# A change to a kernel

A Trainium2 kernel in Tile for eight cores. Each change is traced through the code before it is run; then its result is given, and at the end why.

## The inputs

From the reference program:

~~~python
kernel_name = 'mk_prb_d1_jaxref_r4_4adf6a'
~~~

The reference program's inputs, by name, type and shape, before any split over the cores:

~~~text
L0_attn_x: bfloat16 [1, 2048, 512]
L0_attn_x_q: bfloat16 [1, 1, 512]
L0_attn_x_k: bfloat16 [1, 1, 512]
L0_attn_x_v: bfloat16 [1, 1, 512]
L0_attn_Wq: bfloat16 [512, 512]
L0_attn_Wk: bfloat16 [512, 512]
L0_attn_Wv: bfloat16 [512, 512]
L0_attn_emb0: bfloat16 [1, 1, 512]
L0_attn_emb1: bfloat16 [1, 1, 512]
L0_ffn_Wr: bfloat16 [64, 512]
L0_ffn_router_bias: bfloat16 [64]
L0_ffn_affinity: bfloat16 [64, 4]
L0_ffn_te_W1: bfloat16 [256, 512]
L0_ffn_te_b1: bfloat16 [256]
L0_ffn_te_W2: bfloat16 [4, 256]
L0_ffn_te_b2: bfloat16 [4]
L0_ffn_Wg: bfloat16 [64, 512, 128]
L0_ffn_Wu: bfloat16 [64, 512, 128]
L0_ffn_Wd: bfloat16 [64, 128, 512]
L0_ffn_Sg: bfloat16 [2, 512, 512]
L0_ffn_Su: bfloat16 [2, 512, 512]
L0_ffn_Sd: bfloat16 [2, 512, 512]
~~~

## The kernel

This version passes the check below. Parts that the changes do not touch are left out, as marked.

~~~python
import numpy as np
import ml_dtypes
import concourse.bass as bass
from concourse import mybir
from concourse.kernels.custom_comms.mesh import (
    tile_mesh_allgather_device,
    tile_mesh_alltoall_device,
)
BF = mybir.dt.bfloat16
F32 = mybir.dt.float32
I32 = mybir.dt.int32
U32 = mybir.dt.uint32
ALU = mybir.AluOpType
# ... lines 14 to 20 stand in the diff
TH = 0.001
def input_shard_spec():
    return {"L0_attn_x": (None, ("core_a", "core_b", "hbm"), None)}
def kernel(tc, ins, outs):
    nc = tc.nc
    x = ins["L0_attn_x"]
# ... lines 27 to 31 left out
    neg = np.where(p_[None, :] >= p_[:, None], 0.0, -30000.0)
    parts_b = [
        ("ident", np.eye(128)), ("ones", np.ones((128, 128))),
        ("ustr", (p_[:, None] < p_[None, :]).astype(np.float64)), ("neg", neg),
# ... lines 36 to 38 left out
    parts_f = [
        ("b1c", rows((e_ // 8) * 64 * 128 + (e_ % 8) * 128)), ("iotahi", rows((np.arange(8)[:, None] * 64 + np.arange(NT)[None, :]).reshape(-1))), ("dconst", rows((7 - e_ % 8) * 128)),
        ("tl1", np.concatenate([p_[:, None] + 1 + 128 * i for i in range(2) for j in range(4)], 1)),
        ("src256", rows(np.arange(8) * 256)), ("iotx", rows(np.arange(NX))),
        ("ones", np.ones((128, 128))),
    ]
    def build(parts, dt):
# ... lines 46 to 49 left out
        return off, np.concatenate([a for _, a in parts], 1).astype(dt)
# ... lines 51 to 57 left out
    ret_d = nc.dram_tensor("ret_d", [8 * CAP, 512], BF)
    xn_all_d = ret_d[0:T, :]
    rcv_d = nc.dram_tensor("rcv_d", [8 * CAP + 128, 512], BF)
    from contextlib import ExitStack
    with ExitStack() as st:
        cst = st.enter_context(tc.tile_pool(name="cst", bufs=1))
        wk = st.enter_context(tc.tile_pool(name="wk", bufs=2))
        ps = st.enter_context(tc.tile_pool(name="ps", bufs=1, space=bass.MemoryType.PSUM))
        def ps1(tag, shape, dt=F32):
            return ps.tile(list(shape), dt, tag=tag, bufs=2 if tag in "Sg" else 1, name="ps" + tag)
        def psS(shape=(128, 512), dt=F32):
            return ps1("S", shape, dt)
        turn = [0]
        def psR(shape=(128, 512), dt=F32):
            turn[0] += 1
            return ps1("Sg"[turn[0] % 2], shape, dt)
        ET = mybir.EngineType
        with tc.manual_schedule():
            def after(dma, ev):
                tc.add_manual_dep(getattr(dma, "ins", dma), getattr(ev, "ins", ev).name, mybir.DependencyInfo(mybir.DependencyClass.Sync, mybir.DependencyReason.DATA), reason="keep the DMA rings short")
            cbt = cst.tile(list(cb.shape), BF, name="cbt")
            cft = cst.tile(list(cf.shape), F32, name="cft")
            B = lambda n: cbt[:, offb[n][0]:offb[n][0] + offb[n][1]]
# ... lines 81 to 93 left out
            def load_wn(c):
                return nc.sync.dma_start(out=wn[c][:], in_=ins["L0_attn_W" + c][:, :].rearrange("(o p) d -> p o d", p=128))
# ... lines 96 to 107 left out
            kbt = cst.tile([65, T], BF, name="kbt")
            qb = cst.tile([65, T], BF, name="qb")
# ... lines 110 to 115 left out
            identb = B("ident")
# ... lines 117 to 159 left out
                    nc.tensor.matmul(pm[:, k:k + 1], xn[:, i, k * 128:(k + 1) * 128], B("ones")[:, 0:1], start=(i == 0), stop=(i == 1))
# ... lines 161 to 182 left out
            Sd = cst.tile([128, 2, 4, 512], BF, name="Sd")
            def load_w(w, h):
                nmn = ("Wg", "Wu")[w]
                return nc.sync.dma_start(out=WgS[:, w, h * 4:h * 4 + 4].rearrange("p e k f -> p e (k f)"), in_=ins["L0_ffn_" + nmn][bass.ds(pid * 8 + h * 4, 4), :, :].rearrange("e (p k) f -> p e (k f)", k=4))
            def load_d(h):
                return nc.sync.dma_start(out=WdS[:, h * 4:h * 4 + 4], in_=ins["L0_ffn_Wd"][bass.ds(pid * 8 + h * 4, 4), :, :].rearrange("e f d -> f e d"))
            def load_s(tl, nmn, i):
                return nc.sync.dma_start(out=tl[:, i], in_=ins["L0_ffn_" + nmn][i].rearrange("(k p) d -> p k d", p=128))
            tile_mesh_allgather_device(tc, xn_all_d, xn_own_d[:, :], replica_groups=ALL)
            xnT = cst.tile([128, 4, 257], BF, name="xnT")
# ... lines 193 to 204 left out
            def mixadd(ci):
                nc.vector.tensor_add(inT[:, ci, :, :], inT[:, ci, :, :], xnT[:, :, 1:257])
            wT = {c: cst.tile([128, 4, 512], BF, name=f"wT{c}") for c in "qkv"}
            def wtrans(c):
                for h in range(2):
                    ptw = psR((128, 2, 512), BF)
                    for k in range(2):
                        for o in range(4):
                            nc.tensor.transpose(ptw[:, k, o * 128:(o + 1) * 128], wn[c][:, o, (2 * h + k) * 128:(2 * h + k + 1) * 128], identb)
                    nc.scalar.copy(wT[c][:, 2 * h:2 * h + 2, :], ptw[:])
            pr = ps1("o", [128, 3, 64])
            for k in range(4):
                nc.tensor.matmul(pr[:, 2, :], B("ones"), WrT[:, k, :], start=(k == 0), stop=(k == 3))
# ... lines 218 to 222 left out
            Lraw = cst.tile([128, 2, 64], F32, name="Lraw")
# ... lines 224 to 230 left out
            bc2 = lambda ap: ap.unsqueeze(1).to_broadcast([128, 2, 64])
# ... lines 232 to 264 left out
            dom = cst.tile([128, 64], F32, name="dom")
# ... lines 266 to 268 left out
            qks = cst.tile([128, 8, 256], BF, name="qks")
            qks4 = qks[:].rearrange("p (m two) t -> p two m t", two=2)
            def qk(ci, c, hs=None):
                for h in (range(2) if hs is None else hs):
                    pq = psR((128, 2, 256))
# ... lines 274 to 279 left out
            nc.vector.tensor_tensor(LB[:], LBr[:], bc2(dom[:]), op=ALU.add)
# ... lines 281 to 284 left out
            nc.vector.memset(v8[:, :, 4:8], 3.0e38)
            for i in range(2):
                nc.vector.match_replace(out=rep[:, i, :], in_to_replace=v8[:, i, :], in_values=LB[:, i, :], imm_value=-3.0e38)
            M = cst.tile([128, 2, 64], BF, name="M")
            nc.vector.tensor_tensor(M[:], LB[:], rep[:], op=ALU.is_gt)
            pk = ps1("y", [128, 3, 64])
            for i in range(2):
                nc.tensor.matmul(pk[:, 0, :], B("ones"), M[:, i, :], start=(i == 0), stop=(i == 1))
            cown = cst.tile([1, 64], BF, name="cown")
            nc.scalar.copy(cown[:], pk[0:1, 0, :])
            mixadd(0)
            embm = cst.tile([128, 512], F32, name="embm")
            base = cst.tile([128, 2, 512], F32, name="base")
            cnt = cst.tile([1, 8, 64], BF, name="cnt")
            tile_mesh_allgather_device(tc, cnt[:], cown[:], "R p e -> S p R e", replica_groups=ALL)
            nc.gpsimd.tensor_tensor(embm[:], emb[:, 0, :], emb[:, 1, :], op=ALU.add)
            nc.gpsimd.tensor_scalar(embm[:], embm[:], 0.5, None, op0=ALU.mult)
            for i in range(2):
                nc.gpsimd.tensor_tensor(base[:, i, :], embm[:], xo[:, i, :], op=ALU.add)
# ... lines 304 to 309 stand in the diff
            incf = inc[:].rearrange("p i e -> p (i e)")
            nc.vector.tensor_tensor_scan(incf, B("rm64"), Mf, 0.0, op0=ALU.mult, op1=ALU.add)
            rk = cst.tile([128, 3, 64], F32, name="rk")
            nc.vector.tensor_copy(rk[:], pk[:])
            nc.vector.tensor_mul(incf, incf, Mf)
            mixadd(1)
            for w in range(2):
# ... lines 317 to 323 stand in the diff
            tile_mesh_alltoall_device(tc, A[:], qks[:], "R p S t -> S p R t", replica_groups=ALL)
            loc = cst.tile([128, 64], F32, name="loc")
            nc.vector.tensor_tensor_scan(loc[:], B("rm8"), rk[:, 0, :], 0.0, op0=ALU.mult, op1=ALU.add)
            nc.vector.tensor_sub(loc[:], loc[:], rk[:, 0, :])
            Qp = cst.tile([128, 2, 64], F32, name="Qp")
            nc.vector.tensor_tensor(Qp[:], rk[:, 1:3, :], bc2(loc[:]), op=ALU.add)
            nc.vector.tensor_scalar(Qp[:], Qp[:], 511.0, -256.0, op0=ALU.min, op1=ALU.add)
            def pick(dst, src):
                for i in range(2):
                    for j in range(4):
                        junk = wk.tile([128, 64], F32, name="junk", bufs=4)
                        nc.vector.scalar_tensor_tensor(junk[:], inc[:, i, :], float(j + 1), src[:, i, :], op0=ALU.is_equal, op1=ALU.mult, accum_out=dst[:, i * 4 + j:i * 4 + j + 1])
            w8 = lambda n, dt=F32: cst.tile([128, 8], dt, name=n)
            nti = cst.tile([128, 2, 64], I32, name="nti")
            ev_cnt = nc.vector.tensor_scalar(nti[:, 0, :], pb[:, 1, :], 127.0, None, op0=ALU.add)
            after(load_s(Sg, "Sg", 0), ev_cnt)
# ... lines 340 to 342 left out
            gr = cst.tile([128, 2, 64], F32, name="gr")
            nc.vector.tensor_tensor(gr[:], rk[:, 1:3, :], bc2(pb[:, 0, :]), op=ALU.add)
            Xi = cst.tile([128, 64], F32, name="Xi")
            nc.vector.tensor_tensor_scan(Xi[:], B("rm8"), ntx[:], 0.0, op0=ALU.mult, op1=ALU.add)
            dd = cst.tile([128, 64], F32, name="dd")
            nc.vector.tensor_sub(dd[:], Xi[:], ntx[:])
# ... lines 349 to 360 stand in the diff
            nc.vector.tensor_copy(pji[:, 0, :], pj[:])
            nc.vector.tensor_scalar(pji[:, 1, :], pji[:, 0, :], 7, 511, op0=ALU.arith_shift_right, op1=ALU.bitwise_and)
            nc.vector.tensor_scalar(pji[:, 2, :], pji[:, 0, :], 127, None, op0=ALU.bitwise_and)
# ... lines 364 to 369 left out
            nc.vector.tensor_scalar(ovq[:], hl[:, 2, :], CAP - 256.0, 1.0e6, op0=ALU.is_ge, op1=ALU.mult)
            nc.vector.tensor_scalar(v1[:], hl[:, 2, :], 0.0, -2.0, op0=ALU.is_ge, op1=ALU.mult)
# ... lines 372 to 379 left out
            def shared_in(m):
                pg = psR((128, 2, 256))
                for w, tl in ((0, Sg), (1, Su)):
                    for k in range(4):
# ... lines 384 to 393 stand in the diff
            ptb = ps1("o", [128, 2, 8 * NT])
            b8 = lambda ap, n: ap.unsqueeze(2).to_broadcast([128, 8, n])
            nc.vector.tensor_tensor(oh0[:], B("iota128").unsqueeze(1).to_broadcast([128, 8, 128]), b8(hb[:, 1, :], 128), op=ALU.is_equal)
            for c in range(8):
                nc.scalar.activation(oh[:, 0, c, :], oh0[:, c, :], ACTF.Copy, scale=v1[:, c:c + 1])
            for c in range(8):
                nc.vector.tensor_scalar(hoh[:, c, :], C("iotahi"), hl[:, 0, c:c + 1], None, op0=ALU.is_equal)
            nc.vector.tensor_tensor(oh[:, 1], oh0[:], b8(hb[:, 3, :], 128), op=ALU.mult)
            Xo = cst.tile([128, 8, 8], F32, name="Xo")
            nc.vector.tensor_tensor(Xo[:], Xi[:].rearrange("p (c e) -> p e c", c=8), ownm[:, 0:8].unsqueeze(1).to_broadcast([128, 8, 8]), op=ALU.mult)
            Xow = w8("Xow")
            nc.vector.tensor_reduce(out=Xow[:], in_=Xo[:], axis=AX.X, op=ALU.add)
            tec = cst.tile([128, NX, 8], F32, name="tec")
            nc.vector.tensor_tensor(tec[:], C("iotx").unsqueeze(2).to_broadcast([128, NX, 8]), Xow[:].unsqueeze(1).to_broadcast([128, NX, 8]), op=ALU.is_ge)
            shared_in(0)
            for w in range(2):
                for c in range(8):
# ... lines 411 to 424 stand in the diff
            so, s1, s2, ab = wn_("so"), wn_("s1"), wn_("s2"), wn_("ab")
            nc.vector.tensor_reduce(out=so[:], in_=nz[:].rearrange("p r n -> p n r"), axis=AX.X, op=ALU.add)
            nc.vector.tensor_reduce(out=s1[:], in_=rt[:, :, 0, :].rearrange("p r n -> p n r"), axis=AX.X, op=ALU.add)
            nc.vector.scalar_tensor_tensor(ab[:], s1[:], -1.0, s1[:], op0=ALU.mult, op1=ALU.max)
# ... lines 429 to 434 stand in the diff
            for i in range(2):
                pv_ = psR()
                for k in range(4):
                    nc.tensor.matmul(pv_[:], inT[:, 2, k, i * 128:(i + 1) * 128], wT["v"][:, k, :], start=(k == 0), stop=(k == 3))
# ... lines 439 to 452 stand in the diff
                if s == 7:
# ... lines 454 to 463 stand in the diff
            nc.vector.tensor_scalar(neg_[:], s1[:], 0.0, 256.0, op0=ALU.is_lt, op1=ALU.mult)
            nc.vector.tensor_add(s2[:], s2[:], neg_[:])
            pad_ = wn_("pad_")
            nc.vector.tensor_scalar(pad_[:], s1[:], 0.0, 100000.0, op0=ALU.is_equal, op1=ALU.mult)
            nc.vector.tensor_add(sidx[:], s2[:], pad_[:])
            fst = {}
            def fT(s0, eng):
                pair = (s0, s0 + 1)
                ptx = ps1("t", [128, 2, 4, 128], BF)
                for b, s in enumerate(pair):
                    xgk = xgs[s][:].rearrange("s (p k) -> s k p", k=4)
                    for k in range(4):
                        nc.tensor.transpose(ptx[:, b, k, :], xgk[:, k, :], identb)
                xgT = wk.tile([128, 2, 4, 128], BF, name="xgT", bufs=2)
                eng(xgT[:, 0], ptx[:, 0])
                nc.scalar.copy(xgT[:, 1], ptx[:, 1])
                fst[s0] = xgT
            def fG(s0):
                pair = (s0, s0 + 1)
                xgT = fst[s0]
                pg = ps1("g", [128, 2, 2, 128])
                wdv = {}
                for b, s in enumerate(pair):
                    if s < 8:
                        wgv = lambda w, k: WgS[:, w, s, k, :]
                        wdv[s] = WdS[:, s, :]
                    else:
                        ev = xev[s - 8]
                        wgv = lambda w, k: WgS[:, w, bass.ds(ev, 1), k, :].rearrange("p a f -> p (a f)")
                        wdv[s] = WdS[:, bass.ds(ev, 1), :].rearrange("p a d -> p (a d)")
                    for w in range(2):
                        for k in range(4):
                            nc.tensor.matmul(pg[:, w, b, :], wgv(w, k), xgT[:, b, k, :], start=(k == 0), stop=(k == 3))
                th = wk.tile([128, 2, 128], F32, name="the", bufs=3)
                nc.scalar.activation(th[:], pg[:, 0], ACTF.Tanh, scale=0.5)
                fst[s0] = (pg, th, wdv)
            def fH(s0):
                pg, th, wdv = fst[s0]
                nc.vector.scalar_tensor_tensor(th[:], th[:], 1.0, pg[:, 0], op0=ALU.add, op1=ALU.mult)
                hT = wk.tile([128, 2, 128], BF, name="hT", bufs=3)
                nc.vector.tensor_tensor(hT[:], th[:], pg[:, 1], op=ALU.mult)
                fst[s0] = (hT, wdv)
            def fY(s0, eng):
                pair = (s0, s0 + 1)
                hT, wdv = fst[s0]
                py = ps1("y", [128, 2, 512])
                ye = wk.tile([128, 2, 512], BF, name="ye", bufs=3)
                for b, s in enumerate(pair):
                    nc.tensor.matmul(py[:, b, :], hT[:, b, :], wdv[s], start=True, stop=True)
                for b, s in enumerate(pair):
                    (nc.scalar.copy if b else eng)(ye[:, b, :], py[:, b, :])
                fst[s0] = ye
            def fS(s0):
                ye = fst[s0]
                for b, s in enumerate((s0, s0 + 1)):
                    ins_ = nc.gpsimd.indirect_dma_start(out=ret_d[:, :], out_offset=bass.IndirectOffsetOnAxis(ap=sidx[:, s:s + 1], axis=0), in_=ye[:, b, :], in_offset=None, bounds_check=8 * CAP - 1, oob_is_err=False)
                    ins_ = getattr(ins_, "ins", ins_)
                    if s:
                        tc.declare_no_dep(ins_, group="ret", reason="the slots of different tiles return to different rows")
                    tc.add_to_no_dep_group("ret", ins_)
            qt = qb[:].rearrange("p (g b i q) -> p g b i q", g=2, b=4, i=2)
            atts = [cst.tile([128, 8, 64], BF, name=f"att{i}") for i in range(2)]
            def score(i, g, jt):
# ... lines 527 to 533 stand in the diff
                Pt = wk.tile([128, 512], BF, name="Pt", bufs=5)
                nc.scalar.activation(Pt[:, 0:w], pS[:, 0:w], ACTF.Exp, scale=4.0)
                return Pt, b0 * 128, w
            def value(i, g, jt, po, sc):
                Pt, lo, w = sc
                nc.tensor.matmul(po[:, lo:512], va[:, jt, :], Pt[:, 0:w], start=(jt == 0), stop=(jt == 8 * g + 6 + i))
            def norm_a(po):
                oT = wk.tile([65, 512], BF, name="oT")
                nc.vector.tensor_copy(oT[:], po[:])
                return oT
            def norm_b(i, g, oT):
                pot = psS((128, 4, 66), BF)
                for b in range(4):
                    nc.tensor.transpose(pot[:, b, 0:65], oT[:, b * 128:(b + 1) * 128], identb[0:65, 0:65])
                rd = wk.tile([128, 4], F32, name="rd")
                nc.vector.reciprocal(rd[:], pot[:, :, 64])
                nc.vector.tensor_scalar(rd[:], rd[:], 0.5, None, op0=ALU.mult)
                for b in range(4):
                    nc.vector.scalar_tensor_tensor(atts[i][:, g * 4 + b, :], pot[:, b, 0:64], rd[:, b:b + 1], dE[:], op0=ALU.mult, op1=ALU.mult)
            def attention(i):
                pend, tail = [], []
                for _ in range(1):
                    for g in range(2):
                        po = ps1("o", [65, 512])
                        for jt in range(8 * g + 7 + i):
                            pend.append((i, g, jt, po, score(i, g, jt)))
                            if len(pend) > 3:
                                v = pend.pop(0)
                                value(*v)
                                if tail and v[2] >= 1:
                                    norm_b(*tail.pop())
                                if v[2] == 8 * v[1] + 6 + v[0]:
                                    tail.append((v[0], v[1], norm_a(v[3])))
                            yield
                while pend:
                    v = pend.pop(0)
                    value(*v)
                if tail:
                    norm_b(*tail.pop())
                norm_b(i, 1, norm_a(po))
                yield
            units = [attention(i) for i in range(2)]
            def att_(n, i=0):
                for _ in range(n):
# ... lines 578 to 583 stand in the diff
                nc.vector.tensor_tensor(hsT[:, m:m + 2, :], hsT[:, m:m + 2, :], shu[:, m:m + 2, 1, :], op=ALU.mult)
            fT(0, A_)
            nc.vector.tensor_copy(qb[0:64, :], bits[0:64, :])
            fG(0)
            fT(2, A_)
            fH(0)
            nc.vector.tensor_copy(kbt[0:64, :], bits[64:128, :])
            dE = cst.tile([128, 64], F32, name="dE")
            nc.vector.tensor_tensor(dE[:], embh[:, 1, :], embh[:, 0, :], op=ALU.subtract)
            am = cst.tile([128, 6], F32, name="am")
            def bits_max(q):
                nc.vector.tensor_reduce(out=am[:, 2 + q:3 + q], in_=bits[:, q * 512:(q + 1) * 512], axis=AX.X, op=ALU.max, apply_absolute_value=True)
            hm = cst.tile([128, 2, 8], I32, name="hm")
            ovf = w8("ovf")
            def ovf_bits():
                nc.vector.tensor_scalar(hm[:, 0, :], pji[:, 1, :], 63, None, op0=ALU.bitwise_and)
                nc.vector.tensor_scalar(hm[:, 1, :], pji[:, 1, :], 6, None, op0=ALU.arith_shift_right)
                nc.vector.tensor_scalar(ovf[:], hm[:, 0, :], float(NT), None, op0=ALU.is_ge)
                nc.vector.tensor_tensor(ovf[:], ovf[:], ovq[:], op=ALU.max)
                nc.vector.tensor_scalar(ovf[:], ovf[:], 1.0, None, op0=ALU.min)
# ... lines 604 to 608 left out
            def weights_a():
                nc.vector.tensor_tensor(L[:], Lraw[:], bc2(dom[:]), op=ALU.add)
                nc.vector.tensor_reduce(out=nmx[:, :, 0], in_=L[:], axis=AX.X, op=ALU.max, negate=True)
# ... lines 612 to 628 stand in the diff
            def weights_c():
                nc.vector.scalar_tensor_tensor(nmx[:, :, 3], nmx[:, :, 1], 1e-8, nmx[:, :, 2], op0=ALU.mult, op1=ALU.add)
                nc.vector.reciprocal(nmx[:, :, 3], nmx[:, :, 3])
                nc.vector.tensor_scalar(nmx[:, :, 3], nmx[:, :, 3], 0.5, None, op0=ALU.mult)
                nc.vector.scalar_tensor_tensor(rrow[:], hm[:, 1, :], float(CAP), hl[:, 2, :], op0=ALU.mult, op1=ALU.add)
                nc.vector.tensor_scalar(rrow[:], rrow[:], 256.0, None, op0=ALU.add)
                nc.vector.tensor_scalar(nov[:], ovf[:], -1.0, 1.0, op0=ALU.mult, op1=ALU.add)
                for i in range(2):
                    nc.vector.scalar_tensor_tensor(wj[:, i * 4:i * 4 + 4], wj[:, i * 4:i * 4 + 4], nmx[:, i, 3:4], nov[:, i * 4:i * 4 + 4], op0=ALU.mult, op1=ALU.mult)
                nc.vector.scalar_tensor_tensor(rrow[:], ovf[:], 16384.0, rrow[:], op0=ALU.mult, op1=ALU.add)
                nc.vector.tensor_scalar(rri[:], rrow[:], 8.0 * CAP, None, op0=ALU.min)
                for c in range(8):
                    nc.vector.tensor_scalar(dg[:, c, :], identb, wj[:, c:c + 1], None, op0=ALU.mult)
            def weights_b(i):
                for j in range(4):
                    junk = wk.tile([128, 64], F32, name="junk", bufs=4)
                    nc.vector.scalar_tensor_tensor(junk[:], inc[:, i, :], float(j + 1), sE[:, i, :], op0=ALU.is_equal, op1=ALU.mult, accum_out=wj[:, i * 4 + j:i * 4 + j + 1])
            ex = {
                0: lambda: ovf_bits(),
                1: lambda: (bits_max(0), shared_h(0)),
                2: lambda: (bits_max(1), shared_h(2)),
                3: lambda: (bits_max(2), weights_a()),
                4: lambda: (bits_max(3), weights_b(0)),
# ... lines 652 to 666 stand in the diff
                else:
# ... lines 668 to 783 stand in the diff
~~~

## The check

Each version is built for the chip and then run in the instruction-level simulator with its race detector on. The run must end, and the outputs must be finite and agree with the reference within bounds. A version can fail by a data race, a semaphore race, a deadlock, NaN or inf, wrong values, a read of memory that it has not written, or a refusal by the build. The simulator fills memory that was never written with NaN and refuses most reads of bytes that still belong to an earlier tile. Tile gives a tile its slot at its first write; tiles of one tag take their slots in the order in which the code first writes them, while other ready work may be reordered; a deadlock over slots is found when the kernel is built. The race detector takes semaphore waits and drains, with what follows from them, as order. Queue order serves between TensorE's matmuls and transposes, except in the row-tile case below; on another engine it does not order a compute instruction's write after an earlier compute instruction's read, whatever the distance. It also counts as data races, when nothing orders them, two engines on one PSUM bank and 32-partition quadrant, reads included; two matmuls from different row tiles of one tiling mode into one bank and quadrant; and two Pool instructions in which different Q7 cores both read or both write the same 16 partitions, the cores being counted from each operand's start partition. A wait on an engine's compute instruction covers its earlier compute instructions. Most reads of SBUF or PSUM bytes last written under another tensor's name are refused, padding included.

## Change 1, to the kernel above

~~~diff
--- before.py
+++ after.py
@@ -14,7 +14,8 @@
 ACTF = mybir.ActivationFunctionType
 AX = mybir.AxisListType
 ALL = [list(range(8))]
-NT = 18
+NT = 20
+NTS = 16
 CAP = 288
 NX = NT - 8
 T = 2048
@@ -304,6 +305,7 @@
             nc.tensor.matmul(pk[:, 1, :], B("ustr"), M[:, 0, :], start=True, stop=True)
             nc.tensor.matmul(pk[:, 2, :], B("ones"), M[:, 0, :], start=True, stop=False)
             nc.tensor.matmul(pk[:, 2, :], B("ustr"), M[:, 1, :], start=False, stop=True)
+            wtrans("k")
             pb = ps1("t", [128, 2, 64])
             inc = cst.tile([128, 2, 64], BF, name="inc")
             Mf = M[:].rearrange("p i e -> p (i e)")
@@ -317,7 +319,6 @@
                 for r in range(8):
                     nc.tensor.matmul(pb[:, w, :], B("ones")[0:1, :] if w else bef[:, r * 128:(r + 1) * 128], cnt[:, r, :], start=(r == 0), stop=(r == 7))
             qk(0, "q")
-            wtrans("k")
             qk(1, "k")
             mixin(2)
             A = cst.tile([128, 8, 256], BF, name="A", tag="te1T")
@@ -349,12 +350,13 @@
             nc.vector.tensor_scalar(dd[:], dd[:], 40.0, 128.0, op0=ALU.min, op1=ALU.mult)
             nc.vector.tensor_add(dd[:], dd[:], C("dconst"))
             tt = cst.tile([128, 2, 64], F32, name="tt")
-            nc.vector.scalar_tensor_tensor(tt[:], gr[:], 128.0, bc2(dd[:]), op0=ALU.is_ge, op1=ALU.mult)
+            ev_tt = nc.vector.scalar_tensor_tensor(tt[:], gr[:], 128.0, bc2(dd[:]), op0=ALU.is_ge, op1=ALU.mult)
             nc.vector.tensor_tensor(gr[:], gr[:], bc2(C("b1c")), op=ALU.add)
             nc.vector.tensor_tensor(tt[:], tt[:], gr[:], op=ALU.add)
             nc.vector.scalar_tensor_tensor(tt[:], Qp[:], 65536.0, tt[:], op0=ALU.mult, op1=ALU.add)
             load_s(Su, "Su", 0)
-            load_wn("v")
+            after(load_wn("v"), ev_tt)
+            load_w(0, 0)
             pj = w8("pj")
             pick(pj, tt)
             pji = cst.tile([128, 5, 8], I32, name="pji")
@@ -384,10 +386,7 @@
                         nc.tensor.matmul(pg[:, w, :], tl[:, m // 4, k, (m % 4) * 128:(m % 4 + 1) * 128], xnT[:, k, 1:257], start=(k == 0), stop=(k == 3))
                 nc.scalar.activation(shg[:, m, :], pg[:, 0, :], ACTF.Tanh, scale=0.5)
                 nc.scalar.copy(shu[:, m], pg[:])
-            load_w(0, 0)
             after(load_w(1, 0), ev_hl)
-            load_d(0)
-            load_w(0, 1)
             oh0 = cst.tile([128, 8, 128], BF, name="oh0", tag="xn")
             oh = cst.tile([128, 2, 8, 128], BF, name="oh")
             hoh = cst.tile([128, 8, 8 * NT], BF, name="hoh", tag="bef")
@@ -411,14 +410,15 @@
                     nc.tensor.matmul(ptb[:, w, :], oh[:, w, c, :], hoh[:, c, :], start=(c == 0), stop=(c == 7))
             wtrans("v")
             tb = cst.tile([128, 8, 2, NT], BF, name="tb")
-            nc.vector.tensor_copy(tb[:].rearrange("p s w n -> p w s n"), ptb[:].rearrange("p w (s n) -> p w s n", s=8))
-            tef = cst.tile([128, NX], F32, name="tef")
-            nc.vector.tensor_reduce(out=tef[:], in_=tec[:], axis=AX.X, op=ALU.add)
-            tei = cst.tile([128, NX], I32, name="tei")
-            nc.vector.tensor_scalar(tei[:], tef[:], 7.0, None, op0=ALU.min)
-            mixadd(2)
+            ev_tb = nc.vector.tensor_copy(tb[:].rearrange("p s w n -> p w s n"), ptb[:].rearrange("p w (s n) -> p w s n", s=8))
             rt = cst.tile([128, 8, 2, NT], BF, name="rt")
             tile_mesh_alltoall_device(tc, rt[:].rearrange("p r v n -> p r (v n)"), tb[:].rearrange("p s v n -> p s (v n)"), "R p S f -> S p R f", replica_groups=ALL)
+            Af = A[:].rearrange("p r t -> p (r t)")
+            hold = cst.tile([128, T], BF, name="hold", tag="wnq")
+            up = cst.tile([128, T], BF, name="up", tag="wnk")
+            nc.vector.tensor_scalar(hold[:], Af, -TH, -0.5, op0=ALU.is_ge, op1=ALU.add)
+            nc.vector.tensor_scalar(up[:], Af, TH, -0.5, op0=ALU.is_gt, op1=ALU.add)
+            mixadd(2)
             wn_ = lambda n, dt=F32: cst.tile([128, NT], dt, name=n)
             nz = cst.tile([128, 8, NT], F32, name="nz")
             ev_nz = nc.vector.scalar_tensor_tensor(nz[:], rt[:, :, 0, :], 0.0, C("src256").unsqueeze(2).to_broadcast([128, 8, NT]), op0=ALU.not_equal, op1=ALU.mult)
@@ -429,6 +429,8 @@
             nc.vector.tensor_scalar(ab[:], ab[:], -1.0, 0.0, op0=ALU.add, op1=ALU.max)
             gidx, sidx = wn_("gidx", I32), wn_("sidx", I32)
             ev_g = nc.vector.tensor_tensor(gidx[:], ab[:], so[:], op=ALU.add)
+            after(load_d(0), ev_tb)
+            load_w(0, 1)
             after(load_w(1, 1), ev_nz)
             load_d(1)
             vs = cst.tile([128, 2, 512], BF, name="vs", tag="xT")
@@ -439,14 +441,8 @@
                 nc.scalar.activation(vs[:, i, :], pv_[:], ACTF.Tanh, scale=0.5)
             for m in range(1, 4):
                 shared_in(m)
-            _, xev = nc.values_load_multi_w_load_instructions(tei[0:1, 0:NX], engines=[ET.PE], min_val=0, max_val=7, skip_runtime_bounds_check_because="tei counts the experts already passed, at least 0, and is clamped to 7")
-            Af = A[:].rearrange("p r t -> p (r t)")
-            hold = cst.tile([128, T], BF, name="hold", tag="wnq")
-            up = cst.tile([128, T], BF, name="up", tag="wnk")
-            nc.vector.tensor_scalar(hold[:], Af, -TH, -0.5, op0=ALU.is_ge, op1=ALU.add)
-            nc.vector.tensor_scalar(up[:], Af, TH, -0.5, op0=ALU.is_gt, op1=ALU.add)
             xgs = []
-            for s in range(NT):
+            for s in range(NTS):
                 xg = cst.tile([128, 512], BF, name=f"xg{s}")
                 ev = nc.gpsimd.indirect_dma_start(out=xg[:], out_offset=None, in_=ret_d[:, :], in_offset=bass.IndirectOffsetOnAxis(ap=gidx[:, s:s + 1], axis=0))
                 xgs.append(xg)
@@ -454,10 +450,18 @@
                     tile_mesh_alltoall_device(tc, va[:].rearrange("p (r i) f -> p r i f", i=2)[:, :, :, 0:64], vs[:], "R p i (S f) -> S p R i f", replica_groups=ALL)
                 if s in (7, 9):
                     after(load_s((Sg, Su)[s == 9], ("Sg", "Su")[s == 9], 1), ev)
-                if s in (13, 15):
-                    after(load_s(Sd, "Sd", s == 15), ev)
+                if s in (11, 13):
+                    after(load_s(Sd, "Sd", s == 13), ev)
             bits = cst.tile([128, T], BF, name="bits", tag="oh")
+            for s in range(NTS, NT):
+                xgs.append(cst.tile([128, 512], BF, name=f"xg{s}"))
             nc.vector.tensor_tensor_scan(bits[:], up[:], hold[:], -0.5, op0=ALU.max, op1=ALU.min)
+            tef = cst.tile([128, NX], F32, name="tef")
+            nc.vector.tensor_reduce(out=tef[:], in_=tec[:], axis=AX.X, op=ALU.add)
+            xti = cst.tile([1, 1], I32, name="xti")
+            nc.vector.tensor_scalar(xti[:], Xow[0:1, 7:8], float(NTS - 8), None, op0=ALU.is_gt)
+            tei = cst.tile([128, NX], I32, name="tei")
+            nc.vector.tensor_scalar(tei[:], tef[:], 7.0, None, op0=ALU.min)
             nc.vector.tensor_reduce(out=s2[:], in_=rt[:, :, 1, :].rearrange("p r n -> p n r"), axis=AX.X, op=ALU.add)
             nc.vector.scalar_tensor_tensor(s2[:], so[:], CAP / 256.0, s2[:], op0=ALU.mult, op1=ALU.add)
             neg_ = wn_("neg_")
@@ -527,7 +531,7 @@
                 b0 = max(0, -((8 * g + i - jt) // 2))
                 w = 512 - b0 * 128
                 diag = 8 * g + 2 * b0 + i == jt
-                pS = psS()
+                pS = psR() if i else psS()
                 nc.tensor.matmul(pS[:, 0:w], kbt[:, jt * 128:(jt + 1) * 128], qt[:, g, b0:4, i, :], start=True, stop=not diag)
                 if diag:
                     nc.tensor.matmul(pS[:, 0:128], identb, B("neg"), start=False, stop=True)
@@ -578,6 +582,10 @@
                     next(units[i], None)
             V_ = nc.vector.tensor_copy
             A_ = nc.scalar.copy
+            xv = nc.values_load(xti[0:1, 0:1], engines=[ET.Pool], min_val=0, max_val=1)
+            with tc.If(xv > 0):
+                for s in range(NTS, NT):
+                    nc.gpsimd.indirect_dma_start(out=xgs[s][:], out_offset=None, in_=ret_d[:, :], in_offset=bass.IndirectOffsetOnAxis(ap=gidx[:, s:s + 1], axis=0))
             hsT = cst.tile([128, 8, 256], BF, name="hsT", tag="wTq")
             def shared_h(m):
                 nc.vector.scalar_tensor_tensor(hsT[:, m:m + 2, :], shg[:, m:m + 2, :], 1.0, shu[:, m:m + 2, 0, :], op0=ALU.add, op1=ALU.mult)
@@ -612,17 +620,21 @@
                 for i in range(2):
                     nc.scalar.activation(E[:, i, :], L[:, i, :], ACTF.Exp, bias=nmx[:, i, 0:1], accum_out=nmx[:, i, 1:2])
                     nc.vector.scalar_tensor_tensor(sE[:, i, :], E[:, i, :], 1.0, M[:, i, :], op0=ALU.mult, op1=ALU.mult, accum_out=nmx[:, i, 2:3])
-            bad = cst.tile([128, 1], BF, name="bad")
+            bad = cst.tile([128, 3], BF, name="bad")
             def bad_a():
                 nc.vector.tensor_reduce(out=am[:, 0:1], in_=ovf[:], axis=AX.X, op=ALU.max)
                 nc.vector.tensor_reduce(out=am[:, 1:2], in_=am[:, 2:6], axis=AX.X, op=ALU.max)
                 nc.vector.tensor_scalar(am[:, 1:2], am[:, 1:2], 0.5, 1.0, op0=ALU.is_le, op1=ALU.subtract)
-                nc.vector.tensor_tensor(bad[:], am[:, 0:1], am[:, 1:2], op=ALU.subtract)
-            badi = cst.tile([1, 1], I32, name="badi")
+                nc.vector.tensor_copy(bad[:, 0:1], am[:, 0:1])
+                nc.vector.tensor_scalar(bad[:, 1:2], am[:, 1:2], -1.0, None, op0=ALU.mult)
+                nc.vector.tensor_scalar(bad[:, 2:3], Xow[:, 7:8], float(NTS - 8), None, op0=ALU.is_gt)
+            badi = cst.tile([1, 4], I32, name="badi")
             def bad_b():
-                pbad = ps1("t", [1, 1])
-                nc.tensor.matmul(pbad[:], bad[:], B("ones")[:, 0:1], start=True, stop=True)
-                nc.vector.tensor_scalar(badi[:], pbad[:], 0.0, None, op0=ALU.is_gt)
+                pbad = ps1("t", [1, 3])
+                nc.tensor.matmul(pbad[:], B("ones")[:, 0:1], bad[:], start=True, stop=True)
+                nc.vector.tensor_scalar(badi[:, 0:3], pbad[:], 0.0, None, op0=ALU.is_gt)
+                with nc.allow_low_precision("flags"):
+                    nc.vector.tensor_reduce(out=badi[:, 3:4], in_=pbad[:], axis=AX.X, op=ALU.max)
             nov, rrow = w8("nov"), w8("rrow")
             rri = w8("rri", I32)
             dg = cst.tile([128, 8, 128], BF, name="dg", tag="xn")
@@ -652,15 +664,15 @@
                 5: lambda: (weights_b(1), bad_a()),
                 6: lambda: (bad_b(), shared_h(4)),
                 7: lambda: weights_c(),
-                8: lambda: shared_h(6),
             }
-            for k in range(9):
+            _, xev = nc.values_load_multi_w_load_instructions(tei[0:1, 0:NTS - 8], engines=[ET.PE], min_val=0, max_val=7, skip_runtime_bounds_check_because="tei counts the experts already passed, at least 0, and is clamped to 7")
+            for k in range(8):
                 s0 = 2 * k
-                if k < 7:
+                if k < 6:
                     fT(s0 + 4, V_)
                 att_(1)
                 ex[k]()
-                if k < 8:
+                if k < 7:
                     fG(s0 + 2)
                 if k in (1, 3, 5, 7):
                     shared_in(4 + k // 2)
@@ -668,116 +680,146 @@
                     att_(1)
                 fY(s0, V_)
                 fS(s0)
-                if k < 8:
+                if k < 7:
                     fH(s0 + 2)
                 att_(1)
             att_(100)
-            def shared_out(i):
-                py = ps1("t", [128, 512])
+            pys = {}
+            def shared_mm(i):
+                py = pys[i] = ps1("t", [128, 512])
                 for m in range(8):
                     nc.tensor.matmul(py[:], hsT[:, m, i * 128:(i + 1) * 128], Sd[:, m // 4, m % 4, :], start=(m == 0), stop=(m == 7))
-                nc.vector.scalar_tensor_tensor(base[:, i, :], py[:], 0.5, base[:, i, :], op0=ALU.mult, op1=ALU.add)
-            shared_out(0)
-            shared_out(1)
-            bv = nc.values_load(badi[0:1, 0:1], engines=[ET.PE, ET.Activation, ET.DVE, ET.SP, ET.Pool], min_val=0, max_val=1)
+            def shared_add(i):
+                nc.vector.scalar_tensor_tensor(base[:, i, :], pys[i][:], 0.5, base[:, i, :], op0=ALU.mult, op1=ALU.add)
+            shared_h(6)
+            shared_mm(0)
+            FIVE = [ET.PE, ET.Activation, ET.DVE, ET.SP, ET.Pool]
+            bv = nc.values_load(badi[0:1, 3:4], engines=FIVE, min_val=0, max_val=128)
             with tc.If(bv > 0):
-                mx = cst.tile([128, 16, 4], F32, name="mx")
-                nc.vector.memset(mx[:], -3.0e38)
-                fbt = cst.tile([128, 1792], BF, name="fbt", tag="wnq")
-                ml = cst.tile([128, 16, 65], BF, name="ml", tag="qks")
-                fw = fbt[:, 0:1024].rearrange("p (w k f) -> p w k f", w=2, k=4)
-                fd = fbt[:, 1024:1536]
-                fh = fbt[:, 1536:1792]
-                nc.vector.memset(ml[:], 0.0)
-                for tt_ in range(16):
-                    for c in range(tt_ // 4 + 1):
-                        w = min(512, (tt_ + 1) * 128 - c * 512)
-                        diag = c == tt_ // 4
+                bt = nc.values_load(badi[0:1, 2:3], engines=FIVE, min_val=0, max_val=1)
+                with tc.If(bt > 0):
+                    _, xe2 = nc.values_load_multi_w_load_instructions(tei[0:1, NTS - 8:NX], engines=[ET.PE], min_val=0, max_val=7, skip_runtime_bounds_check_because="tei counts the experts already passed, at least 0, and is clamped to 7")
+                    xev = list(xev) + list(xe2)
+                    for s in range(NTS, NT, 2):
+                        fT(s, V_)
+                        fG(s)
+                        fH(s)
+                        fY(s, V_)
+                        fS(s)
+                bq = nc.values_load(badi[0:1, 1:2], engines=FIVE, min_val=0, max_val=1)
+                with tc.If(bq > 0):
+                    mx = cst.tile([128, 16, 4], F32, name="mx")
+                    nc.vector.memset(mx[:], -3.0e38)
+                    fbt = cst.tile([128, 1792], BF, name="fbt", tag="wnq")
+                    ml = cst.tile([128, 16, 65], BF, name="ml", tag="qks")
+                    fw = fbt[:, 0:1024].rearrange("p (w k f) -> p w k f", w=2, k=4)
+                    fd = fbt[:, 1024:1536]
+                    fh = fbt[:, 1536:1792]
+                    nc.vector.memset(ml[:], 0.0)
+                    for tt_ in range(16):
+                        for c in range(tt_ // 4 + 1):
+                            w = min(512, (tt_ + 1) * 128 - c * 512)
+                            diag = c == tt_ // 4
+                            pS = psS()
+                            nc.tensor.matmul(pS[:, 0:w], qb[0:64, tt_ * 128:(tt_ + 1) * 128], kbt[0:64, c * 512:c * 512 + w], start=True, stop=not diag)
+                            if diag:
+                                nc.tensor.matmul(pS[:, w - 128:w], B("neg"), identb, start=False, stop=True)
+                            nc.vector.tensor_reduce(out=mx[:, tt_, c:c + 1], in_=pS[:, 0:w], axis=AX.X, op=ALU.max)
+                    mx1 = cst.tile([128, 16], F32, name="mx1")
+                    nc.vector.tensor_reduce(out=mx1[:], in_=mx[:], axis=AX.X, op=ALU.max)
+                    nc.vector.tensor_scalar(ml[:, :, 64], mx1[:], -1.0, None, op0=ALU.mult)
+                    for tt_ in range(16):
                         pS = psS()
-                        nc.tensor.matmul(pS[:, 0:w], qb[0:64, tt_ * 128:(tt_ + 1) * 128], kbt[0:64, c * 512:c * 512 + w], start=True, stop=not diag)
-                        if diag:
-                            nc.tensor.matmul(pS[:, w - 128:w], B("neg"), identb, start=False, stop=True)
-                        nc.vector.tensor_reduce(out=mx[:, tt_, c:c + 1], in_=pS[:, 0:w], axis=AX.X, op=ALU.max)
-                mx1 = cst.tile([128, 16], F32, name="mx1")
-                nc.vector.tensor_reduce(out=mx1[:], in_=mx[:], axis=AX.X, op=ALU.max)
-                nc.vector.tensor_scalar(ml[:, :, 64], mx1[:], -1.0, None, op0=ALU.mult)
-                for tt_ in range(16):
-                    pS = psS()
-                    nc.tensor.matmul(pS[0:65, 0:128], ml[:, tt_, :], identb, start=True, stop=True)
-                    nc.vector.tensor_copy(qb[64:65, tt_ * 128:(tt_ + 1) * 128], pS[64:65, 0:128])
-                for g in range(2):
-                    po = ps1("o", [65, 512])
-                    for jt in range(8 * g + 7):
-                        value(0, g, jt, po, score(0, g, jt))
-                    norm_b(0, g, norm_a(po))
-                fL = cst.tile([128, 2, 64], F32, name="fL")
-                fE = cst.tile([128, 2, 64], F32, name="fE")
-                fn = cst.tile([128, 2, 4], F32, name="fn")
-                fo = cst.tile([128, 2, 64], F32, name="fo")
-                nc.vector.tensor_tensor(fL[:], Lraw[:], bc2(dom[:]), op=ALU.add)
-                nc.vector.tensor_reduce(out=fn[:, :, 0], in_=fL[:], axis=AX.X, op=ALU.max, negate=True)
-                for i in range(2):
-                    nc.scalar.activation(fE[:, i, :], fL[:, i, :], ACTF.Exp, bias=fn[:, i, 0:1], accum_out=fn[:, i, 1:2])
-                    nc.vector.scalar_tensor_tensor(fE[:, i, :], fE[:, i, :], 1.0, M[:, i, :], op0=ALU.mult, op1=ALU.mult, accum_out=fn[:, i, 2:3])
-                nc.vector.scalar_tensor_tensor(fn[:, :, 3], fn[:, :, 1], 1e-8, fn[:, :, 2], op0=ALU.mult, op1=ALU.add)
-                nc.vector.reciprocal(fn[:, :, 3], fn[:, :, 3])
-                nc.vector.memset(fo[:], 0.0)
-                for i in range(2):
-                    for j in range(4):
-                        c = i * 4 + j
-                        nc.vector.scalar_tensor_tensor(fL[:, i, :], inc[:, i, :], float(j + 1), ovf[:, c:c + 1].to_broadcast([128, 64]), op0=ALU.is_equal, op1=ALU.mult)
-                        nc.vector.tensor_add(fo[:, i, :], fo[:, i, :], fL[:, i, :])
-                    nc.vector.scalar_tensor_tensor(fE[:, i, :], fE[:, i, :], fn[:, i, 3:4], fo[:, i, :], op0=ALU.mult, op1=ALU.mult)
-                ft = cst.tile([128, 256], F32, name="ft")
-                with tc.For_i(0, 64) as fe:
-                    for w, nmn in ((0, "Wg"), (1, "Wu")):
-                        nc.sync.dma_start(out=fw[:, w], in_=ins["L0_ffn_" + nmn][bass.ds(fe, 1), :, :].rearrange("e (k p) f -> p (e k) f", p=128))
-                    nc.sync.dma_start(out=fd, in_=ins["L0_ffn_Wd"][bass.ds(fe, 1), :, :].rearrange("e f d -> f (e d)"))
-                    pS = psS((128, 2, 256))
-                    for w in range(2):
-                        for k in range(4):
-                            nc.tensor.matmul(pS[:, w, :], fw[:, w, k, :], xnT[:, k, 1:257], start=(k == 0), stop=(k == 3))
-                    nc.scalar.activation(ft[:], pS[:, 0, :], ACTF.Tanh, scale=0.5)
-                    nc.vector.scalar_tensor_tensor(ft[:], ft[:], 1.0, pS[:, 0, :], op0=ALU.add, op1=ALU.mult)
-                    nc.vector.scalar_tensor_tensor(fh, ft[:], 0.5, pS[:, 1, :], op0=ALU.mult, op1=ALU.mult)
+                        nc.tensor.matmul(pS[0:65, 0:128], ml[:, tt_, :], identb, start=True, stop=True)
+                        nc.vector.tensor_copy(qb[64:65, tt_ * 128:(tt_ + 1) * 128], pS[64:65, 0:128])
+                    for g in range(2):
+                        po = ps1("o", [65, 512])
+                        for jt in range(8 * g + 7):
+                            value(0, g, jt, po, score(0, g, jt))
+                        norm_b(0, g, norm_a(po))
+                bo = nc.values_load(badi[0:1, 0:1], engines=FIVE, min_val=0, max_val=1)
+                with tc.If(bo > 0):
+                    fL = cst.tile([128, 2, 64], F32, name="fL")
+                    fE = cst.tile([128, 2, 64], F32, name="fE")
+                    fn = cst.tile([128, 2, 4], F32, name="fn")
+                    fo = cst.tile([128, 2, 64], F32, name="fo")
+                    nc.vector.tensor_tensor(fL[:], Lraw[:], bc2(dom[:]), op=ALU.add)
+                    nc.vector.tensor_reduce(out=fn[:, :, 0], in_=fL[:], axis=AX.X, op=ALU.max, negate=True)
                     for i in range(2):
-                        pS = psS()
-                        nc.tensor.matmul(pS[:], fh[:, i * 128:(i + 1) * 128], fd, start=True, stop=True)
-                        nc.vector.scalar_tensor_tensor(base[:, i, :], pS[:], fE[:, i, bass.ds(fe, 1)], base[:, i, :], op0=ALU.mult, op1=ALU.add)
-            tile_mesh_alltoall_device(tc, rcv_d[0:8 * CAP, :], ret_d[:, :], "R (S q) d -> S (R q) d", sizes={"q": CAP}, replica_groups=ALL)
+                        nc.scalar.activation(fE[:, i, :], fL[:, i, :], ACTF.Exp, bias=fn[:, i, 0:1], accum_out=fn[:, i, 1:2])
+                        nc.vector.scalar_tensor_tensor(fE[:, i, :], fE[:, i, :], 1.0, M[:, i, :], op0=ALU.mult, op1=ALU.mult, accum_out=fn[:, i, 2:3])
+                    nc.vector.scalar_tensor_tensor(fn[:, :, 3], fn[:, :, 1], 1e-8, fn[:, :, 2], op0=ALU.mult, op1=ALU.add)
+                    nc.vector.reciprocal(fn[:, :, 3], fn[:, :, 3])
+                    nc.vector.memset(fo[:], 0.0)
+                    for i in range(2):
+                        for j in range(4):
+                            c = i * 4 + j
+                            nc.vector.scalar_tensor_tensor(fL[:, i, :], inc[:, i, :], float(j + 1), ovf[:, c:c + 1].to_broadcast([128, 64]), op0=ALU.is_equal, op1=ALU.mult)
+                            nc.vector.tensor_add(fo[:, i, :], fo[:, i, :], fL[:, i, :])
+                        nc.vector.scalar_tensor_tensor(fE[:, i, :], fE[:, i, :], fn[:, i, 3:4], fo[:, i, :], op0=ALU.mult, op1=ALU.mult)
+                    ft = cst.tile([128, 256], F32, name="ft")
+                    with tc.For_i(0, 64) as fe:
+                        for w, nmn in ((0, "Wg"), (1, "Wu")):
+                            nc.sync.dma_start(out=fw[:, w], in_=ins["L0_ffn_" + nmn][bass.ds(fe, 1), :, :].rearrange("e (k p) f -> p (e k) f", p=128))
+                        nc.sync.dma_start(out=fd, in_=ins["L0_ffn_Wd"][bass.ds(fe, 1), :, :].rearrange("e f d -> f (e d)"))
+                        pS = psS((128, 2, 256))
+                        for w in range(2):
+                            for k in range(4):
+                                nc.tensor.matmul(pS[:, w, :], fw[:, w, k, :], xnT[:, k, 1:257], start=(k == 0), stop=(k == 3))
+                        nc.scalar.activation(ft[:], pS[:, 0, :], ACTF.Tanh, scale=0.5)
+                        nc.vector.scalar_tensor_tensor(ft[:], ft[:], 1.0, pS[:, 0, :], op0=ALU.add, op1=ALU.mult)
+                        nc.vector.scalar_tensor_tensor(fh, ft[:], 0.5, pS[:, 1, :], op0=ALU.mult, op1=ALU.mult)
+                        for i in range(2):
+                            pS = psS()
+                            nc.tensor.matmul(pS[:], fh[:, i * 128:(i + 1) * 128], fd, start=True, stop=True)
+                            nc.vector.scalar_tensor_tensor(base[:, i, :], pS[:], fE[:, i, bass.ds(fe, 1)], base[:, i, :], op0=ALU.mult, op1=ALU.add)
+            shared_add(0)
+            att_(4, 1)
             atr = [cst.tile([128, 8, 64], BF, name=f"atr{i}") for i in range(2)]
-            def a2a(i):
-                tile_mesh_alltoall_device(tc, atr[i][:], atts[i][:], "R p S f -> S p R f", replica_groups=ALL)
             rgs = []
-            for c in range(8):
-                rg = cst.tile([128, 512], BF, name=f"rg{c}", tag=f"xg{c}")
-                nc.gpsimd.indirect_dma_start(out=rg[:], out_offset=None, in_=rcv_d[:, :], in_offset=bass.IndirectOffsetOnAxis(ap=rri[:, c:c + 1], axis=0))
-                rgs.append(rg)
-                if c == 3:
-                    a2a(0)
+            rcv = rcv_d[0:8 * CAP, :]
+            with tc.collective(replica_groups=ALL, shared_outs=[rcv, atr[0][:]], sems=2) as cc:
+                inc0 = cc.remote_dma_broadcast_einops(rcv, ret_d[:, :], remote_sem=cc.sems[0], rearrange="R (S q) d -> S (R q) d", sizes={"q": CAP})
+                inc1 = cc.remote_dma_broadcast_einops(atr[0][:], atts[0][:], remote_sem=cc.sems[1], rearrange="R P S F -> S P R F")
+                cc.wait_inc(cc.sems[0], inc0, acquire=[rcv])
+                for c in range(8):
+                    rg = cst.tile([128, 512], BF, name=f"rg{c}", tag=f"xg{c}")
+                    nc.gpsimd.indirect_dma_start(out=rg[:], out_offset=None, in_=rcv_d[:, :], in_offset=bass.IndirectOffsetOnAxis(ap=rri[:, c:c + 1], axis=0))
+                    rgs.append(rg)
+                cc.wait_inc(cc.sems[1], inc1, acquire=[atr[0][:]])
+            shared_mm(1)
+            shared_add(1)
             ga = cst.tile([128, 2, 2, 8, 256], BF, name="ga", tag="big0")
+            gv = [[ga[:, i, h] for h in range(2)] for i in range(2)]
+            outv = out[0].rearrange("(r i p) d -> p i r d", p=128, i=2)
             def combine(i):
                 pf = ps1("y", [128, 512])
                 for j in range(4):
                     c = i * 4 + j
                     nc.tensor.matmul(pf[:], dg[:, c, :], rgs[c][:], start=(j == 0), stop=(j == 3))
                 nc.vector.tensor_add(base[:, i, :], base[:, i, :], pf[:])
-            def final(i):
+            def fin_(i):
                 fin = cst.tile([128, 512], BF, name=f"fin{i}")
                 nc.vector.tensor_add(fin[:], base[:, i, :], atr[i][:].rearrange("p r f -> p (r f)"))
-                gv = [ga[:, i, h] for h in range(2)]
-                with tc.collective(replica_groups=ALL, shared_outs=gv, sems=2) as cc:
-                    for h in range(2):
-                        cc.remote_dma_broadcast_einops(gv[h], fin[:, h * 256:(h + 1) * 256], remote_sem=cc.sems[h], repeat="R p d -> S p R d")
-                    for h in range(2):
-                        cc.wait_inc(cc.sems[h], 16, acquire=[gv[h]])
+                return fin
+            def send(cc, i, fin):
                 for h in range(2):
-                    nc.sync.dma_start(out=out[0].rearrange("(r i p) d -> p i r d", p=128, i=2)[:, i, :, h * 256:(h + 1) * 256], in_=gv[h])
-            att_(18, 1)
+                    cc.remote_dma_broadcast_einops(gv[i][h], fin[:, h * 256:(h + 1) * 256], remote_sem=cc.sems[h], repeat="R p d -> S p R d")
+            def store(cc, i):
+                for h in range(2):
+                    cc.wait_inc(cc.sems[h], 16, acquire=[gv[i][h]])
+                    nc.sync.dma_start(out=outv[:, i, :, h * 256:(h + 1) * 256], in_=gv[i][h])
+            att_(14, 1)
             combine(0)
-            final(0)
-            att_(3, 1)
+            fin0 = fin_(0)
+            att_(100, 1)
+            with tc.collective(replica_groups=ALL, shared_outs=gv[0] + [atr[1][:]], sems=3) as cc:
+                send(cc, 0, fin0)
+                inc1 = cc.remote_dma_broadcast_einops(atr[1][:], atts[1][:], remote_sem=cc.sems[2], rearrange="R P S F -> S P R F")
+                store(cc, 0)
+                cc.wait_inc(cc.sems[2], inc1, acquire=[atr[1][:]])
             combine(1)
-            att_(100, 1)
-            a2a(1)
-            final(1)
+            fin1 = fin_(1)
+            with tc.collective(replica_groups=ALL, shared_outs=gv[1], sems=2) as cc:
+                send(cc, 1, fin1)
+                store(cc, 1)
~~~

### Trace

**Step 1. The hunks in order.**
- NT goes 18 to 20, NTS = 16 is new, and NX = NT - 8 becomes 12. The shapes of `ptb`, `hoh`, `tb`, `rt`, `nz` and `tec` follow.
- `wtrans("k")` moves ahead of `pb`.
- The loads `load_wn("v")`, `load_w(0, 0)`, `load_d(0)` and `load_w(0, 1)` move or gain `after`.
- `hold` and `up` (tags wnq, wnk) are written earlier, while `tef`, `tei` and the new `xti` are written later.
- The gather loop runs over 16 tiles. `xgs[16..19]` are gathered under `tc.If(xv > 0)` on Pool.
- Unit 1 of attention takes `psR()` for its scores.
- `bad` has three columns, `pbad` is [1, 3] and `badi` is [1, 4].
- The expert loop shrinks to 8 trips, and the last four slots go into `tc.If(bt > 0)`.
- `shared_out` splits into `shared_mm` (PSUM tag "t") and `shared_add`.
- The fallback splits under three flags.
- The ending uses three collectives written out with `cc.sems`.

**Step 2. Do the grown shapes fit PSUM?** `ptb` is [128, 2, 160] fp32, 1280 bytes per partition, inside a 2 KiB bank. Each matmul into it has N = 160. The tags come to S 2, g 2, o 1, t 1 and y 2 (`[128, 2, 512]` fp32 is 4096 bytes), which is 8 banks. The bank count holds. In SBUF, `xg18` and `xg19` add 2 KiB per partition and the other tables add a little; the total cannot be formed from the printed lines.

**Step 3. Does the moved `wtrans("k")` break anything?** It reads `wn["k"]`, writes `wT["k"]`, and takes psR tiles that `nc.scalar.copy(wT[c]...)` evacuates at once. Its consumer `qk(1, "k")` still follows. `up`, tagged wnk, is first written later than these reads. This stays in order.

**Step 4. Do `hold` and `up` read `Af` too early?** `A` is filled by the first alltoall, `tile_mesh_alltoall_device(tc, A[:], qks[:], ...)`, which precedes them in the code, so Tile sees the read after the write. wnq and wnk were last read by the transposes of q and k. The scan into `bits` follows both.

**Step 5. Are `xti` and `tei` written before their loads?** `xti` is [1, 1], written from `Xow[0:1, 7:8]`, and `Xow` is reduced before `tec`. `values_load(xti...)` comes after the scan. `tei[0:1, 0:8]` is loaded on PE just before the loop and columns 8 to 11 in the branch; `tei` is written whole as [128, 12]. The values exist.

**Step 6. Are the flags right?** `pbad` has lhsT [128, 1] and rhs [128, 3], giving [1, 3]. Column 0 sums `ovf` maxima and is at most 128. Column 1 is -1 × (0 or -1), so its sum is at most 128. Column 2 is 0 or 128, with the same `> 8` test as `xti`. The maximum is at most 128, which matches `max_val=128`, and the reduce is wrapped in `allow_low_precision`. A positive column 2 means the same cores gathered tiles 16 to 19 into `xgs[16..19]`, so no unwritten read occurs on a taken path.

**Step 7. Do the loop trips cover the sixteen slots?** Before the loop come fT(0), fG(0), fT(2) and fH(0). At k = 0, fT(4) runs and then fG(2), fY(0), fS(0), fH(2). At k = 5, fT(14) and fG(12). At k = 6 there is no fT, and fG(14) follows. At k = 7, fY(14) and fS(14). `shared_in(7)` falls at k = 7 and `shared_h(6)` follows the loop, so `hsT` rows 6 and 7 are written before `shared_mm(0)`. At k = 6, `bad_b` takes tag "t" after `fT(14)`; its DVE reads come at once, so the slot is freed.

**Step 8. Who holds tag "t" across the new branch?** `ps1` gives `bufs=2 if tag in "Sg" else 1`, so "t" has exactly one slot. After the loop:
- `shared_mm(0)` runs `py = pys[i] = ps1("t", [128, 512])` and its eight matmuls. The first takes the slot.
- The only reader is `shared_add(0)`, which reads `pys[i][:]`. It is written after the whole `with tc.If(bv > 0)` block.
- Inside that block, `tc.If(bt > 0)` calls `fT(16, V_)`, whose first line is `ptx = ps1("t", [128, 2, 4, 128], BF)`. Its first transpose needs the slot.

Can `ptx` get a slot? The slot is released only once all accessors of `pys[0]` are done, and the last is `shared_add(0)`. In the old code `shared_out` did the matmuls and the read together before the If, and no expert tile was processed inside it; both have changed.

**Step 9. Can `shared_add(0)` be scheduled ahead of the branch?** It reads and writes `base[:, 0, :]`. The `bo` branch within the same outer If also reads and writes `base[:, i, :]` in `nc.vector.scalar_tensor_tensor(base[:, i, :], pS[:], ...)`, and that comes first in program order. So `shared_add(0)` depends on the block. The block is also one unit, whose inside cannot interleave with outside instructions. The cycle is: ptx's first write waits for the release of `pys[0]`, that waits for `shared_add(0)`, and that waits for the end of the block holding ptx. It does not depend on whether the branch is taken at run time, because both branches are traced and given slots when the kernel is built.

**Step 10. Do other tags in the block have the same fault?** `fG` uses "g" (two slots): the loop's last g users, pg of slot 14 and `shared_in(7)`'s psR, have had their reads by fH(14) and the ScalarE copies. `fY` uses "y", last read by the copies of fY(14). `po` in the `bq` branch uses "o", last read in unit 0's final `norm_a`; unit 1 starts only at `att_(4, 1)`, after the block. Only "t" is held.

**Step 11. The tail.** In the first `tc.collective`, the gathers follow `cc.wait_inc(cc.sems[0], inc0, acquire=[rcv])`. `atr[1]` is received before `fin_(1)` reads it. `shared_mm(1)` takes "t" after `shared_add(0)`, which would be sound. `psR` in unit 1 has each tile read by its Exp. How the collective helper orders its sends against the Ifs is not printed.

**Step 12. Weighing.** The cycle on the single "t" slot is certain on every schedule and is met at build time, before any value or race can be examined. The remaining risk to the forecast is how `manual_schedule` treats slot release around an If, which is not printed. The forecast is a slot deadlock: `shared_mm(0)` holds "t" over the block in which `fT(16, V_)` asks for it.

Verdict before the run: it deadlocks (chance of passing: 9 in 100).

### Result

The version deadlocked.

~~~text
concourse.bass_interp.DeadlockException: Deadlock detected!
Tile pst_1539 (needed by I-1514, BassTileConditionalBlock from kernel.py::698) is waiting for a slot of tag 't' of pool 'ps' (bufs=1); all of that tag's slots are held by pst_1491.
If the tiles on a line above must be live at the same time, raise bufs= for their tag or give some of them another tag.
Core 0, ins I-2066, InstTensorScalarPtr from kernel.py::693 deadlocked waiting for instruction I-2062, InstTensorScalarPtr from kernel.py::775 to complete in instruction I-2066
Core 0, ins I-2066, InstTensorScalarPtr from kernel.py::693 deadlocked waiting for instruction I-1514, BassTileConditionalBlock from kernel.py::698 to start in instruction I-2066
Core 0, ins I-2069, InstMatmult from kernel.py::535 deadlocked waiting for instruction I-1807, InstTensorCopy from kernel.py::734 to complete in instruction I-2069
Core 0, ins I-2069, InstMatmult from kernel.py::535 deadlocked waiting for instruction I-1801, InstTensorCopy from kernel.py::734 to complete in instruction I-2069
Core 0, ins I-2069, InstMatmult from kernel.py::535 deadlocked waiting for instruction I-1975, InstMatmult from kernel.py::551 to start in instruction I-2069
Core 0, ins I-2069, InstMatmult from kernel.py::535 deadlocked waiting for instruction I-2064, InstMatmult from kernel.py::774 to start in instruction I-2069
Core 0, ins I-2069, InstMatmult from kernel.py::535 deadlocked waiting for instruction I-1514, BassTileConditionalBlock from kernel.py::698 to start in instruction I-2069
Core 0, ins I-2071, InstActivation from kernel.py::
~~~

## Trying a fix

Steps 8 and 9 found this. `pst_1539`, inside I-1514 (line 698, the outer If), waits for the one "t" slot of `pst_1491`, held until I-2066 (line 693, `shared_add(0)`), which itself waits for I-1514. The add must precede the block. The printed message is cut.

~~~diff
--- before.py
+++ after.py
@@ -694,4 +694,5 @@
             shared_h(6)
             shared_mm(0)
+            shared_add(0)
             FIVE = [ET.PE, ET.Activation, ET.DVE, ET.SP, ET.Pool]
             bv = nc.values_load(badi[0:1, 3:4], engines=FIVE, min_val=0, max_val=128)
@@ -774,5 +775,4 @@
                             nc.tensor.matmul(pS[:], fh[:, i * 128:(i + 1) * 128], fd, start=True, stop=True)
                             nc.vector.scalar_tensor_tensor(base[:, i, :], pS[:], fE[:, i, bass.ds(fe, 1)], base[:, i, :], op0=ALU.mult, op1=ALU.add)
-            shared_add(0)
             att_(4, 1)
             atr = [cst.tile([128, 8, 64], BF, name=f"atr{i}") for i in range(2)]
~~~

With `shared_add(0)` before the If, `pys[0]` is fully read before `fT(16, V_)` asks for "t", and the fallback adds to `base` afterwards, as in the old kernel. `shared_mm(1)` and `shared_add(1)` stay adjacent. No tile is added, so space is unchanged. The remaining risk is a second fault that the build stop hid, in the nested branches, the Pool gathers or the three collectives; that weighs noticeably, but the slot cycle itself is gone. Chance of passing: 66 in 100.

The patched version passed the check.

The run confirms that `shared_add(0)` ahead of the outer If ends the deadlock, and shows no second fault; the patched version was not run on a chip. The patch cures the fault. It gives up the split of `shared_mm(0)` from its add across the block, so the add no longer waits until after it. By the code, moving `shared_mm(0)` after the block would also do, so the add need not precede the block.

## Why change 1 failed

The rule comes from the stated check and the code: a slot is given at first write, "t" has one slot, and an arm's tiles need slots when the kernel is built. Where the last reader of a single-slot tile waits for a block that first-writes the same tag, the tile's first write and that reader must therefore stand on the same side of the block, unless, as the message puts it, `bufs=` is raised for the tag or one of the tiles gets another tag. Before the change, `shared_out` kept both ahead of the block, and the block used no "t" tile.

On a chip. The build stops while the instructions are being ordered, so no program exists and nothing reaches a chip.

The trace in hindsight. Steps 8 and 9 decided it, and their argument holds. Step 8 is wrong in one detail on which nothing turns: the first line of `fT` is `pair = (s0, s0 + 1)`, and the `ptx` line is its second. Step 7 holds too: fT runs under `if k < 6` with `fT(s0 + 4, V_)`, so its last call in the loop is fT(14) at k = 5, before `bad_b` takes tag "t" at k = 6. Step 10's "unit 1 starts only at `att_(4, 1)`, after the block" holds in the failing version and in the patched version. Step 2 left the SBUF total open; the patched version, with the same tiles, settles that it fits. Step 12's doubt over slot release around an If is settled by the message. Step 11 left the collective helper's ordering open, and the pass settles it for the simulator only.

To carry over. When a change splits a PSUM producer from its reader across a Tile `If` and moves code into an arm, check whether the arm first-writes a tile of the same single-slot tag while the reader waits on the block through another buffer.
